# A change to a kernel

A Trainium2 kernel in Tile for eight cores. Each change is traced through the code before it is run; then its result is given, and at the end why.

## The inputs

From the reference program:

~~~python
kernel_name = 'mk_recurrent_d2_jaxref_r8_69b37c'
~~~

The reference program's inputs, by name, type and shape, before any split over the cores:

~~~text
L0_attn_x: bfloat16 [8, 512, 128]
L0_attn_Wq: bfloat16 [128, 128]
L0_attn_bq: bfloat16 [128]
L0_attn_Wk: bfloat16 [128, 128]
L0_attn_bk: bfloat16 [128]
L0_attn_Wv: bfloat16 [128, 128]
L0_attn_bv: bfloat16 [128]
L0_ffn_gate: bfloat16 [128, 8]
L0_ffn_W1: bfloat16 [8, 128, 256]
L0_ffn_b1: bfloat16 [8, 256]
L0_ffn_W2: bfloat16 [8, 256, 128]
L0_ffn_b2: bfloat16 [8, 128]
L1_attn_norm_w: bfloat16 [128]
L1_attn_in_proj_w: bfloat16 [512, 128]
L1_attn_conv_w: bfloat16 [256, 4]
L1_attn_conv_b: bfloat16 [256]
L1_attn_x_proj_w: bfloat16 [40, 256]
L1_attn_dt_proj_w: bfloat16 [256, 8]
L1_attn_dt_proj_b: bfloat16 [256]
L1_attn_A_log: bfloat16 [256, 16]
L1_attn_D: bfloat16 [256]
L1_attn_out_proj_w: bfloat16 [128, 256]
L1_ffn_centroids: bfloat16 [8, 128]
L1_ffn_gamma: bfloat16 [8, 128]
L1_ffn_beta: bfloat16 [8, 128]
L1_ffn_W1: bfloat16 [8, 512, 128]
L1_ffn_b1: bfloat16 [8, 512]
L1_ffn_W2: bfloat16 [8, 128, 512]
L1_ffn_b2: bfloat16 [8, 128]
~~~

## The kernel

This version passes the check below.

~~~python
import concourse.bass as bass
from concourse import mybir
from concourse.masks import make_identity
from contextlib import ExitStack
F32 = mybir.dt.float32
BF = mybir.dt.bfloat16
HF = mybir.dt.float16
AF = mybir.ActivationFunctionType
OP = mybir.AluOpType
AX = mybir.AxisListType
EPS = 1e-5
NEG = -1.0e30
T, D, TB = 512, 128, 4
E0, H0 = 8, 256
E1, F1 = 8, 512
DI, NS = 256, 16
def input_shard_spec():
    return {"L0_attn_x": (("core_a", "core_b", "hbm"), None, None)}
def kernel(tc, ins, outs):
    nc = tc.nc
    V, S, G, PE, SP = nc.vector, nc.scalar, nc.gpsimd, nc.tensor, nc.sync
    out = outs[0]
    with ExitStack() as ctx:
        cst = ctx.enter_context(tc.tile_pool(name="cst", bufs=1))
        wk = ctx.enter_context(tc.tile_pool(name="wk", bufs=1))
        rot = ctx.enter_context(tc.tile_pool(name="rot", bufs=4))
        pp = ctx.enter_context(tc.tile_pool(name="pp", bufs=1, space=bass.MemoryType.PSUM))
        flip, solo = [0], [False]
        def ps(name, tag=None, shape=(128, 512), dt=F32):
            if tag is None:
                flip[0] += 1
                tag = "pa" if solo[0] or flip[0] % 2 else "pb"
            bufs = {"pa": 3, "pb": 3, "acc": 2}[tag]
            return pp.tile(list(shape), dt, name=name, tag=tag, bufs=bufs)
        def sb(shape, dt, name, tag=None):
            return wk.tile(shape, dt, name=name, tag=tag or name)
        def con(shape, dt, name):
            return cst.tile(shape, dt, name=name)
        def mm(o, a, b, start=True, stop=True):
            PE.matmul(o, lhsT=a, rhs=b, start=start, stop=stop, skip_group_check=True)
        ctx.enter_context(tc.manual_schedule())
        S.preload_act_table_set("exp_and_others")
        wrm = con([128, T], BF, "wrm")
        V.memset(wrm[:], 0.0)
        def zpad(n, name, eng=V):
            t = con([128, n], BF, name)
            eng.memset(t[:], 0.0)
            return t
        vecs = zpad(128, "vecs")
        b20 = zpad(128, "b20")
        bvr = zpad(128, "bvr")
        idb = con([128, 128], BF, "idb")
        make_identity(nc, idb[:])
        cgb = zpad(128, "cgb")
        xpn = zpad(DI, "xpn")
        cbr = zpad(DI, "cbr")
        b11 = zpad(F1, "b11")
        b21 = zpad(128, "b21")
        nhalf = con([128, 4], F32, "nhalf")
        V.memset(nhalf[:], -0.5)
        xb = sb([128, TB, D], BF, "xb")
        gateb, wq, wkk, wv = con([128, E0], BF, "gateb"), con([128, 128], BF, "wq"), con([128, 128], BF, "wkk"), con([128, 128], BF, "wv")
        bqc = con([128, 1], BF, "bqc")
        w10 = con([128, E0, H0], BF, "w10")
        w20 = con([128, E0, 2, 128], BF, "w20")
        winp = con([128, 4, 128], BF, "winp")
        cwb = con([128, 2, 4], BF, "cwb")
        wout = con([128, DI], BF, "wout")
        dtp = con([128, 2, 8], BF, "dtp")
        alog = con([128, 2, NS], BF, "alog")
        w11t = con([128, 1, E1 * F1], BF, "w11t")
        w21t = con([128, 4, E1 * 128], BF, "w21t")
        SP.dma_start(out=xb[:].rearrange("p (h q) d -> p h (q d)", h=2), in_=ins["L0_attn_x"][0, :, :].rearrange("(h p q) d -> p h (q d)", h=2, q=2))
        S.dma_start(out=gateb[:], in_=ins["L0_ffn_gate"][:, :])
        SP.dma_start(out=wkk[:], in_=ins["L0_attn_Wk"][:, :])
        S.dma_start(out=wq[:], in_=ins["L0_attn_Wq"][:, :])
        S.dma_start(out=bqc[:], in_=ins["L0_attn_bq"][:].rearrange("(h o) -> h o", o=1))
        S.dma_start(out=wv[:], in_=ins["L0_attn_Wv"][:, :])
        G.dma_start(out=vecs[0:16, :], in_=ins["L0_ffn_b1"][:, :].rearrange("e (j h) -> (e j) h", h=128))
        G.dma_start(out=vecs[16:17, :], in_=ins["L1_attn_norm_w"][:].rearrange("(o h) -> o h", o=1))
        G.dma_start(out=vecs[17:19, :], in_=ins["L1_attn_dt_proj_b"][:].rearrange("(o h) -> o h", o=2))
        G.dma_start(out=vecs[19:21, :], in_=ins["L1_attn_D"][:].rearrange("(o h) -> o h", o=2))
        for q in range(2):
            SP.dma_start(out=w10[:, q * 4:q * 4 + 4, :], in_=ins["L0_ffn_W1"][q * 4:q * 4 + 4, :, :].rearrange("e d h -> d e h"))
        ones = con([128, T], BF, "ones")
        V.memset(ones[:], 1.0)
        SP.dma_start(out=bvr[0:1, :], in_=ins["L0_attn_bv"][:].rearrange("(o h) -> o h", o=1))
        SP.dma_start(out=cwb[:], in_=ins["L1_attn_conv_w"][:, :].rearrange("(i e) k -> e i k", e=128))
        SP.dma_start(out=cgb[0:8, :], in_=ins["L1_ffn_centroids"][:, :])
        SP.dma_start(out=cgb[8:16, :], in_=ins["L1_ffn_gamma"][:, :])
        SP.dma_start(out=cgb[16:24, :], in_=ins["L1_ffn_beta"][:, :])
        SP.dma_start(out=xpn[0:40, :], in_=ins["L1_attn_x_proj_w"][:, :])
        SP.dma_start(out=winp[:], in_=ins["L1_attn_in_proj_w"][:, :].rearrange("(i e) d -> e i d", e=128))
        SP.dma_start(out=dtp[:], in_=ins["L1_attn_dt_proj_w"][:, :].rearrange("(i e) k -> e i k", e=128))
        SP.dma_start(out=b20[0:8, :], in_=ins["L0_ffn_b2"][:, :])
        for q in range(2):
            SP.dma_start(out=w20[:, q * 4:q * 4 + 4, :, :], in_=ins["L0_ffn_W2"][q * 4:q * 4 + 4, :, :].rearrange("e (j h) d -> h e j d", h=128))
        SP.dma_start(out=wout[:], in_=ins["L1_attn_out_proj_w"][:, :])
        SP.dma_start(out=alog[:], in_=ins["L1_attn_A_log"][:, :].rearrange("(i e) k -> e i k", e=128))
        SP.dma_start(out=cbr[0:1, :], in_=ins["L1_attn_conv_b"][:].rearrange("(o h) -> o h", o=1))
        SP.dma_start(out=b11[0:8, :], in_=ins["L1_ffn_b1"][:, :])
        SP.dma_start(out=b21[0:8, :], in_=ins["L1_ffn_b2"][:, :])
        SP.dma_start_transpose(out=w11t[:], in_=ins["L1_ffn_W1"][:, :, :].rearrange("e f d -> (e f) d"))
        SP.dma_start_transpose(out=w21t[:], in_=ins["L1_ffn_W2"][:, :, :].rearrange("e d f -> (e d) f"))
        idh = con([128, 128], HF, "idh")
        G.tensor_copy(idh[:], idb[:])
        def warm(n, N=512):
            p = ps("pwarm", "pa" if solo[0] else "acc")
            for _ in range(n):
                mm(p[:, 0:N], wrm[:, 0:128], wrm[:, 0:N])
        warm(5)
        def stats(dst, src, nm, tbs):
            st = sb([128, len(tbs), 6], F32, nm + "st%d" % tbs[0])
            for k, t in enumerate(tbs):
                V.bn_stats(st[:, k, :], src[:, t, :])
            for k, t in enumerate(tbs):
                V.bn_aggr(dst[:, t, :], st[:, k, :])
        mv0 = sb([128, TB, 2], F32, "mv0")
        stats(mv0, xb, "l0", range(TB))
        r0 = sb([128, TB], F32, "r0")
        ve0 = sb([128, TB], F32, "ve0")
        V.tensor_scalar(ve0[:], mv0[:, :, 1], EPS, None, op0=OP.add)
        G.tensor_tensor(r0[:], ve0[:], nhalf[:], op=OP.pow)
        negi = con([128, 128], BF, "negi")
        G.tensor_scalar(negi[:], idb[:], NEG, 1.0, op0=OP.mult, op1=OP.mult)
        id2 = con([128, 128, 2], HF, "id2")
        G.tensor_copy(id2[:], idb[:].unsqueeze(2).to_broadcast([128, 128, 2]))
        pxr = ps("pxr")
        for t in range(TB):
            mm(pxr[:, t * 128:(t + 1) * 128], xb[:, t, :], idb[:])
        warm(3, 256)
        xtr = sb([128, T], BF, "xtr")
        S.copy(xtr[:], pxr[:])
        xn = sb([128, TB, D], HF, "xn")
        for t in range(TB):
            V.tensor_scalar(xn[:, t, :], xb[:, t, :], mv0[:, t, 0:1], r0[:, t:t + 1], op0=OP.subtract, op1=OP.mult)
        plg = ps("plg")
        for t in range(TB):
            mm(plg[:, t * 8:t * 8 + 8], xtr[:, t * 128:(t + 1) * 128], gateb[:])
        mm(plg[:, 32:40], ones[:, 0:128], gateb[:])
        pm = ps("pm")
        mm(pm[:, 0:128], wq[:], wkk[:])
        mm(pm[:, 128:129], wkk[:], bqc[:])
        mqk = con([128, 128], HF, "mqk")
        S.mul(mqk[:], pm[:, 0:128], 1.0 / 128)
        ccol = con([128, 1], F32, "ccol")
        S.mul(ccol[:], pm[:, 128:129], 1.0 / 128)
        warm(4, 256)
        pxt = ps("pxt")
        for t in range(TB):
            mm(pxt[:, t * 128:(t + 1) * 128], xn[:, t, :], idh[:])
        xnt = sb([128, T], HF, "xnt")
        S.copy(xnt[:, 0:256], pxt[:, 0:256])
        V.tensor_copy(xnt[:, 256:512], pxt[:, 256:512])
        pm2 = ps("pm2")
        mm(pm2[:, 256:384], wv[:], idb[:])
        mm(pm2[:, 384:512], vecs[:], idb[:])
        vcol = con([128, 24], F32, "vcol")
        V.tensor_copy(vcol[:], pm2[:, 384:408])
        wvt = con([128, 128], HF, "wvt")
        S.copy(wvt[:], pm2[:, 256:384])
        def b3(a):
            return a.unsqueeze(2).to_broadcast([128, TB, 8])
        def gating():
            lg = sb([128, TB, 8], F32, "lg")
            V.tensor_tensor(lg[:], plg[:, 32:40].unsqueeze(1).to_broadcast([128, TB, 8]), b3(mv0[:, :, 0]), op=OP.mult)
            V.tensor_tensor(lg[:], plg[:, 0:32].rearrange("p (t e) -> p t e", e=8), lg[:], op=OP.subtract)
            m1 = sb([128, TB], F32, "m1")
            V.tensor_reduce(m1[:], lg[:], axis=AX.X, op=OP.max)
            dl = sb([128, TB, 8], F32, "dl")
            V.tensor_tensor(dl[:], lg[:], b3(m1[:]), op=OP.subtract)
            V.tensor_tensor(dl[:], dl[:], b3(r0[:]), op=OP.mult)
            ex0 = sb([128, TB, 8], F32, "ex0")
            S.activation(ex0[:], dl[:], AF.Exp)
            eq = sb([128, TB, 8], F32, "eq")
            V.tensor_scalar(eq[:], dl[:], 0.0, NEG, op0=OP.is_ge, op1=OP.mult)
            V.tensor_tensor(eq[:], eq[:], dl[:], op=OP.add)
            m2 = sb([128, TB], F32, "m2")
            V.tensor_reduce(m2[:], eq[:], axis=AX.X, op=OP.max)
            mk = sb([128, TB, 8], F32, "mk")
            V.tensor_tensor(mk[:], dl[:], b3(m2[:]), op=OP.is_ge)
            yield
            V.tensor_tensor(mk[:], mk[:], ex0[:], op=OP.mult)
            ssum = sb([128, TB], F32, "ssum")
            V.tensor_reduce(ssum[:], mk[:], axis=AX.X, op=OP.add)
            zsum = sb([128, TB], F32, "zsum")
            V.tensor_reduce(zsum[:], ex0[:], axis=AX.X, op=OP.add)
            V.scalar_tensor_tensor(ssum[:], zsum[:], 1e-12, ssum[:], op0=OP.mult, op1=OP.max)
            V.reciprocal(ssum[:], ssum[:])
            V.tensor_tensor(wgt[:], mk[:], b3(ssum[:]), op=OP.mult)
            V.tensor_copy(wgp[:, :, 0:8], wgt[:])
            yield
        wgt = sb([128, TB, 8], F32, "wgt")
        wgp = sb([128, TB, 128], HF, "wgp")
        G.memset(wgp[:], 0.0)
        ohp = sb([128, TB, 128], HF, "ohp")
        amp = sb([128, TB, 128], HF, "amp")
        G.memset(ohp[:], 0.0)
        G.memset(amp[:], 0.0)
        cdg = con([128, 2, 4, 128], BF, "cdg")
        cw32 = con([128, 2, 4], F32, "cw32")
        G.tensor_copy(cw32[:], cwb[:])
        for i in range(2):
            for k in range(4):
                G.tensor_scalar(cdg[:, i, k, :], idb[:], cw32[:, i, k:k + 1], 1.0, op0=OP.mult, op1=OP.mult)
        ddg = con([128, 2, 128], HF, "ddg")
        for i in range(2):
            G.tensor_scalar(ddg[:, i, :], idb[:], vcol[:, 19 + i:20 + i], 0.5, op0=OP.mult, op1=OP.mult)
        cvw = con([128, 2, 4, 128], HF, "cvw")
        zw, wot = con([128, 2, 128], HF, "zw"), con([128, 2, 128], HF, "wot")
        xpt = con([128, 2, 128], HF, "xpt")
        dtpt = con([128, DI], BF, "dtpt")
        cgt = con([128, 24], F32, "cgt")
        centh = con([128, 8], BF, "centh")
        wdt = con([128, 2, DI], HF, "wdt")
        dtpp = con([128, 2, 128], BF, "dtpp")
        G.memset(dtpp[:], 0.0)
        G.tensor_copy(dtpp[:, :, 0:8], dtp[:])
        xpz = con([128, DI], BF, "xpz")
        G.memset(xpz[:], 0.0)
        G.tensor_copy(xpz[0:8, :], xpn[0:8, :])
        G.memset(xpt[:], 0.0)
        def prep1():
            for i in range(2):
                p = ps("pcw")
                mm(p[:], winp[:, i, :], cdg[:, i, :, :].rearrange("p k d -> p (k d)"))
                V.tensor_scalar(cvw[:, i, :, :].rearrange("p k d -> p (k d)"), p[:], vcol[:, 16:17], None, op0=OP.mult)
        def prep2():
            p = ps("pzw")
            for i in range(2):
                mm(p[:, i * 128:(i + 1) * 128], winp[:, 2 + i, :], idb[:])
                mm(p[:, 256 + i * 128:384 + i * 128], wout[:, i * 128:(i + 1) * 128], idb[:])
            S.mul(zw[:].rearrange("p i d -> p (i d)"), p[:, 0:256], vcol[:, 16:17])
            S.mul(wot[:].rearrange("p i d -> p (i d)"), p[:, 256:512], 0.5)
            p = ps("pxp")
            for i in range(2):
                mm(p[:, i * 128:(i + 1) * 128], xpn[:, i * 128:(i + 1) * 128], idb[:])
                mm(p[:, 256 + i * 128:384 + i * 128], dtpp[:, i, :], idb[:])
            S.copy(dtpt[:], p[:, 256:512])
            S.mul(xpt[:, :, 0:40], p[:, 0:256].rearrange("p (i d) -> p i d", d=128)[:, :, 0:40], 0.5)
        def prep3():
            p = ps("pwd")
            for i in range(2):
                mm(p[:, i * 256:(i + 1) * 256], xpz[:, i * 128:(i + 1) * 128], dtpt[:])
            S.mul(wdt[:].rearrange("p i d -> p (i d)"), p[:], 0.5)
        def prep0():
            p = ps("pcg")
            mm(p[:, 0:128], cgb[:], idb[:])
            V.tensor_copy(cgt[:], p[:, 0:24])
        nega = con([128, 2, NS], F32, "nega")
        a0 = sb([128, E0, 2, T], HF, "a0", "big")
        l1n = [0]
        DV = (6, 8, 9, 11, 12, 14)
        def l1(n, dve=()):
            for _ in range(n):
                k = l1n[0]
                l1n[0] += 1
                e, j = k // 2, k % 2
                p = ps("pu0")
                mm(p[:], w10[:, e, j * 128:(j + 1) * 128], xnt[:])
                bcol = vcol[:, k:k + 1]
                if k in dve:
                    V.tensor_scalar(a0[:, e, j, :], p[:], bcol, 0.0, op0=OP.add, op1=OP.max)
                else:
                    S.activation(a0[:, e, j, :], p[:], AF.Relu, bias=bcol)
        warm(3, 256)
        pg = ps("pg")
        mm(pg[:], mqk[:], xnt[:])
        gT = sb([128, T], HF, "gT")
        S.activation(gT[:], pg[:], AF.Identity, bias=ccol[:])
        gt = gating()
        next(gt)
        l1(2)
        nmx = sb([128, TB], BF, "nmx")
        for lb in range(TB):
            sl = slice(lb * 128, (lb + 1) * 128)
            p = ps("psc")
            mm(p[:], gT[:, sl], xnt[:], True, False)
            mm(p[:, sl], idb[:], negi[:], False, True)
            V.tensor_reduce(nmx[:, lb:lb + 1], p[:], axis=AX.X, op=OP.max, negate=True)
        pvv = ps("pvv")
        for t in range(TB):
            sl = slice(t * 128, (t + 1) * 128)
            mm(pvv[:, sl], xnt[:, sl], wvt[:], True, False)
            mm(pvv[:, sl], ones[:, 0:128], bvr[:], False, True)
        v1 = sb([128, TB, 129], HF, "v1")
        G.memset(v1[:, :, 128:129], 1.0)
        S.copy(v1[:, :, 0:128], pvv[:].rearrange("p (t d) -> p t d", d=128))
        prep0()
        G.tensor_copy(centh[:], cgt[:, 0:8])
        w11g = con([128, E1, F1], HF, "w11g")
        bet8 = con([128, E1, 128], BF, "bet8")
        G.memset(bet8[:], 0.0)
        for e in range(E1):
            G.tensor_copy(bet8[:, e, e:e + 1], cgt[:, 16 + e:17 + e])
        b1f = con([128, F1], HF, "b1f")
        for e in range(E1):
            G.tensor_scalar(w11g[:, e, :], w11t[:, 0, e * F1:(e + 1) * F1], cgt[:, 8 + e:9 + e], 1.0, op0=OP.mult, op1=OP.mult)
        l1(3)
        next(gt)
        pt = sb([128, TB, T], HF, "pt", "pt")
        for mb in range(TB):
            sl = slice(mb * 128, (mb + 1) * 128)
            p = ps("pst")
            mm(p[:], xnt[:, sl], gT[:], True, False)
            mm(p[:, sl], idb[:], negi[:], False, False)
            for lb in range(TB):
                mm(p[:, lb * 128:(lb + 1) * 128], nmx[:, lb:lb + 1].to_broadcast([128, 128]), idb[:], False, lb == TB - 1)
            S.activation(pt[:, mb, :], p[:], AF.Exp)
            l1(2, DV)
        l1(3, DV)
        pwt = ps("pwt")
        for t in range(TB):
            mm(pwt[:, t * 128:(t + 1) * 128], wgp[:, t, :], idh[:])
        wgT = sb([128, T], HF, "wgT")
        S.copy(wgT[:], pwt[:])
        rs = sb([128, TB], F32, "rs")
        att = sb([128, TB, D], F32, "att")
        def att_out(k):
            if True:
                pk = ps("patt")
                for q in range(2):
                    lb = 2 * k + q
                    for mb in range(TB):
                        mm(pk[:, q * 129:(q + 1) * 129], pt[:, mb, lb * 128:(lb + 1) * 128], v1[:, mb, :], mb == 0, mb == TB - 1)
                pv3 = pk[:, 0:258].rearrange("p (t d) -> p t d", d=129)
                V.reciprocal(rs[:, 2 * k:2 * k + 2], pv3[:, :, 128])
                for q in range(2):
                    lb = 2 * k + q
                    V.tensor_scalar(att[:, lb, :], pv3[:, q, 0:128], rs[:, lb:lb + 1], 0.5, op0=OP.mult, op1=OP.mult)
        pmoe = ps("pmoe", "acc")
        x1 = sb([128, TB, D], F32, "x1")
        mv1 = sb([128, TB, 2], F32, "mv1")
        va = sb([128, TB], F32, "va")
        rr = sb([128, TB], F32, "rr")
        hn = sb([128, TB, D], HF, "hn")
        hnt = sb([128, T + 4], HF, "hnt")
        G.memset(hnt[:, 0:4], 0.0)
        hnr = hnt[:, 4:T + 4].rearrange("p (h c q) -> p h q c", h=2, q=2)
        th0 = sb([128, T], F32, "th0")
        pend = []
        def acc_flush(keep=0):
            while len(pend) > keep:
                t, hf, yw = pend.pop(0)
                sl = slice(t * 128, (t + 1) * 128)
                for e4 in range(4):
                    mm(pmoe[:, sl], idh[:], yw[:, e4, :], False, hf == 1 and e4 == 3)
        def moe0_tb(t, hook=None):
            sl = slice(t * 128, (t + 1) * 128)
            mm(pmoe[:, sl], wgT[:, sl], b20[:], t == 0, False)
            for hf in range(2):
                p = ps("py0")
                for e4 in range(4):
                    e = hf * 4 + e4
                    for j in range(2):
                        mm(p[:, e4 * 128:(e4 + 1) * 128], a0[:, e, j, sl], w20[:, e, j, :], j == 0, j == 1)
                acc_flush(1)
                if hook is not None and hf == 1:
                    hook()
                yw = rot.tile([128, 4, 128], HF, name="yw")
                if hf == 0:
                    V.tensor_tensor(yw[:], p[:].rearrange("p (e d) -> p e d", d=128),
                                    wgt[:, t, hf * 4:hf * 4 + 4].unsqueeze(2).to_broadcast([128, 4, 128]), op=OP.mult)
                else:
                    for e4 in range(4):
                        S.mul(yw[:, e4, :], p[:, e4 * 128:(e4 + 1) * 128], wgt[:, t, 4 + e4:5 + e4])
                pend.append((t, hf, yw))
        ve1 = sb([128, TB], F32, "ve1")
        rho = sb([128, TB], F32, "rho")
        xn1 = sb([128, TB, D], HF, "xn1")
        def x1_half(k):
            cs = slice(k * 256, (k + 1) * 256)
            ts = slice(2 * k, 2 * k + 2)
            S.activation(th0[:, cs], pmoe[:, cs], AF.Tanh, scale=0.5)
            xv = x1[:, ts, :].rearrange("p t d -> p (t d)")
            V.scalar_tensor_tensor(xv, th0[:, cs], 1.0, pmoe[:, cs], op0=OP.add, op1=OP.mult)
            V.tensor_tensor(xv, xv, att[:, ts, :].rearrange("p t d -> p (t d)"), op=OP.mult)
            V.tensor_tensor(xv, xv, xb[:, ts, :].rearrange("p t d -> p (t d)"), op=OP.add)
            stats(mv1, x1, "l1", [2 * k, 2 * k + 1])
            V.tensor_scalar(va[:, ts], mv1[:, ts, 1], 1.0 + EPS, EPS * EPS, op0=OP.mult, op1=OP.add)
            G.tensor_tensor(rr[:, ts], va[:, ts], nhalf[:, ts], op=OP.pow)
        def rho_both():
            G.tensor_scalar(ve1[:], mv1[:, :, 1], EPS, 1.0, op0=OP.add, op1=OP.mult)
            G.tensor_tensor(rho[:], ve1[:], nhalf[:], op=OP.pow)
            G.tensor_tensor(rho[:], rho[:], va[:], op=OP.mult)
            G.tensor_tensor(rho[:], rho[:], rr[:], op=OP.mult)
        def xn1_all():
            for t in range(TB):
                G.tensor_scalar(xn1[:, t, :], hn[:, t, :], rho[:, t:t + 1], 1.0, op0=OP.mult, op1=OP.mult)
        def hn_half(k):
            for t in (2 * k, 2 * k + 1):
                V.tensor_scalar(hn[:, t, :], x1[:, t, :], mv1[:, t, 0:1], rr[:, t:t + 1], op0=OP.subtract, op1=OP.mult)
        pht = [None]
        def ht_half(k):
            pht[0] = ps("pht")
            for t in (2 * k, 2 * k + 1):
                mm(pht[0][:, t * 128:(t + 1) * 128], hn[:, t, :], idh[:])
            S.copy(hnr[:, k, :, :], pht[0][:, k * 256:(k + 1) * 256].rearrange("p (b c) -> p b c", b=2))
        K = 256
        x1f = x1[:].rearrange("p t d -> p (t d)")
        xi, pdt, pcb, pzz, zth, cls, R = {}, {}, {}, {}, {}, {}, {}
        zs = sb([128, 2, T], HF, "zs")
        dlt = sb([128, 2, T], F32, "dlt")
        du = sb([128, 2, T], HF, "du")
        dut = sb([128, TB, DI], HF, "dut")
        bt = sb([128, 8, TB, 2], HF, "bt")
        bd = sb([128, 8, TB, 128, 2], HF, "bd", "big")
        crep = sb([128, NS, T], HF, "crep")
        mrep = sb([128, E1, T], HF, "mrep")
        oht = sb([128, T], HF, "oht")
        mx = sb([128, TB], F32, "mx")
        al = sb([128, TB], F32, "al")
        am = sb([128, TB, 8], F32, "am")
        amT = sb([128, T], HF, "amT")
        c40 = con([128, 1], F32, "c40")
        G.memset(c40[:], 40.0)
        def hs(k):
            return slice(k * K, (k + 1) * K)
        def front_a(k):
            p = ps("pz")
            for i in range(2):
                mm(p[:, i * K:(i + 1) * K], zw[:, i, :], hnt[:, 4 + k * K:4 + k * K + K])
            zth[k] = sb([128, 2 * K], HF, "zth%d" % k)
            S.activation(zth[k][:], p[:], AF.Tanh, scale=0.5)
            pzz[k] = p
            xi[k] = sb([128, 2, K], HF, "xi%d" % k)
            for i in range(2):
                p = ps("pxi", "pb")
                for c in range(4):
                    mm(p[:, 0:K], cvw[:, i, c, :], hnt[:, 1 + c + k * K:1 + c + k * K + K], c == 0, False)
                mm(p[:, 0:K], cbr[:, i * 128:(i + 1) * 128], ones[:, 0:K], False, True)
                th = rot.tile([128, K], F32, name="th")
                S.activation(th[:], p[:, 0:K], AF.Tanh, scale=0.5)
                V.scalar_tensor_tensor(xi[k][:, i, :], th[:], 1.0, p[:, 0:K], op0=OP.add, op1=OP.mult)
        def zcopy(k):
            zcopy_a(k)
            zcopy_b(k)
        def zcopy_a(k):
            zsb = sb([128, 2 * K], HF, "zsb%d" % k)
            S.copy(zsb[:], pzz[k][:])
            R["zsb", k] = zsb
        def zcopy_b(k):
            zsb = R["zsb", k]
            o = zs[:, :, hs(k)]
            z2 = zsb[:].rearrange("p (i c) -> p i c", i=2)
            G.tensor_tensor(o, zth[k][:].rearrange("p (i c) -> p i c", i=2), z2, op=OP.mult)
            G.tensor_tensor(o, o, z2, op=OP.add)
        def front_b(k):
            p = ps("pdt", "acc")
            for i in range(2):
                for j in range(2):
                    mm(p[:, i * K:(i + 1) * K], wdt[:, j, i * 128:(i + 1) * 128], xi[k][:, j, :], j == 0, j == 1)
            pdt[k] = p
            p = ps("pcb")
            for i in range(2):
                mm(p[:, 0:K], xpt[:, i, :], xi[k][:, i, :], i == 0, i == 1)
            for b in range(2):
                for i in range(2):
                    mm(p[:, K + b * 16:K + b * 16 + 16], xi[k][:, i, b * 128:(b + 1) * 128], xpt[:, i, 8:24], i == 0, i == 1)
            pcb[k] = p
        def softplus_a(k, i):
            cl = rot.tile([128, K], F32, name="cl")
            V.tensor_scalar(cl[:], pdt[k][:, i * K:(i + 1) * K], vcol[:, 17 + i:18 + i], 40.0, op0=OP.add, op1=OP.min)
            cls[k, i] = cl
        def softplus_e(k, i):
            S.activation(cls[k, i][:], cls[k, i][:], AF.Exp)
        def softplus_l(k, i):
            S.activation(cls[k, i][:], cls[k, i][:], AF.Ln, bias=1.0)
        cdr = nc.dram_tensor("cdr", [2, NS, K], HF)
        mdr = nc.dram_tensor("mdr", [2, E1, K], HF)
        def c_out(k):
            csb = sb([128, K], HF, "csb%d" % k)
            S.copy(csb[0:40, :], pcb[k][0:40, 0:K])
            SP.dma_start(out=cdr[k, :, :], in_=csb[24:40, :])
        def c_rep(k, q):
            SP.dma_start(out=crep[:, q * 8:(q + 1) * 8, hs(k)], in_=cdr[k, q * 8:(q + 1) * 8, :].partition_broadcast(128))
        def m_rep(k):
            SP.dma_start(out=mrep[:, :, hs(k)], in_=mdr[k, :, :].partition_broadcast(128))
        def b_out(k):
            V.tensor_copy(bt[:, :, 2 * k:2 * k + 2, :], pcb[k][:, K:K + 32].rearrange("p (b a c) -> p a b c", b=2, c=2))
        def mk_bd(sp, eng=V):
            eng.tensor_tensor(bd[:, sp, :, :, :], id2[:].unsqueeze(1).to_broadcast([128, TB, 128, 2]),
                            bt[:, sp, :, :].unsqueeze(2).to_broadcast([128, TB, 128, 2]), op=OP.mult)
        def delta(k, i):
            V.scalar_tensor_tensor(dlt[:, i, hs(k)], pdt[k][:, i * K:(i + 1) * K], vcol[:, 17 + i:18 + i], cls[k, i][:], op0=OP.add, op1=OP.max)
            V.scalar_tensor_tensor(du[:, i, hs(k)], dlt[:, i, hs(k)], 0.5, xi[k][:, i, :], op0=OP.mult, op1=OP.mult)
        def dut_t(k, i):
            p = ps("pdu")
            for b in range(2):
                t = 2 * k + b
                mm(p[:, b * 128:(b + 1) * 128], du[:, i, t * 128:(t + 1) * 128], idh[:])
            S.copy(dut[:, 2 * k:2 * k + 2, i * 128:(i + 1) * 128], p[:, 0:K].rearrange("p (t d) -> p t d", d=128))
        def route_a1(k):
            R["psc", k] = ps("psc1")
            for b in range(2):
                mm(R["psc", k][:, b * 8:b * 8 + 8], hnr[:, k, b, :], centh[:])
        def route_a2(k):
            ts = slice(2 * k, 2 * k + 2)
            sc = R["psc", k][:, 0:16].rearrange("p (t e) -> p t e", e=8)
            V.tensor_reduce(mx[:, ts], sc, axis=AX.X, op=OP.max)
            V.tensor_tensor(ohp[:, ts, 0:8], sc, mx[:, ts].unsqueeze(2).to_broadcast([128, 2, 8]), op=OP.is_ge)
        def route_b(k):
            p = ps("poh")
            for b in range(2):
                mm(p[:, b * 128:(b + 1) * 128], ohp[:, 2 * k + b, :], idh[:])
            S.copy(oht[:, hs(k)].rearrange("p (c b) -> p b c", b=2), p[:, 0:K].rearrange("p (b c) -> p b c", b=2))
            SP.dma_start(out=mdr[k, :, :], in_=oht[0:8, hs(k)])
        def chain_r():
            V.tensor_tensor(al[:], rho[:], mx[:], op=OP.mult)
            V.tensor_scalar(al[:], al[:], -1.0, 80.0, op0=OP.mult, op1=OP.min)
            yield
            S.activation(al[:], al[:], AF.Exp)
            yield
            yield
            V.tensor_scalar(al[:], al[:], 1.0, None, op0=OP.add)
            V.reciprocal(al[:], al[:])
            V.tensor_tensor(am[:], ohp[:, :, 0:8], b3(al[:]), op=OP.mult)
            V.tensor_copy(amp[:, :, 0:8], am[:])
            yield
            yield
            p = ps("pam")
            for t in range(TB):
                mm(p[:, t * 128:(t + 1) * 128], amp[:, t, :], idh[:])
            S.copy(amT[:], p[:])
        def chain_f():
            softplus_l(0, 1)
            softplus_a(1, 1)
            yield
            softplus_e(1, 1)
            softplus_l(1, 1)
            delta(0, 1)
            yield
            dut_t(0, 1)
            yield
            delta(1, 1)
            yield
            dut_t(1, 1)
        def b1fold():
            p = ps("pb1")
            for e in range(E1):
                mm(p[:], bet8[:, e, :], w11t[:, 0, e * F1:(e + 1) * F1], e == 0, False)
                if e == 1:
                    yield
            mm(p[:], idb[:], b11[:], False, True)
            S.copy(b1f[:], p[:])
        def chain_m():
            xm = sb([128, E1, T], HF, "xm")
            a1 = sb([128, 4, T], HF, "a1")
            def mask(k, e):
                V.tensor_tensor(xm[:, e:e + 2, hs(k)], hnt[:, 4 + k * K:4 + k * K + K].unsqueeze(1).to_broadcast([128, 2, K]),
                                mrep[:, e:e + 2, hs(k)], op=OP.mult)
            def layer1(k):
                for f2 in range(2):
                    p = ps("pu1")
                    for g in range(2):
                        f = f2 * 2 + g
                        o = p[:, g * K:(g + 1) * K]
                        for e in range(E1):
                            mm(o, w11g[:, e, f * 128:(f + 1) * 128], xm[:, e, hs(k)], e == 0, False)
                            if g * 8 + e in (5, 11):
                                yield
                        mm(o, b1f[:, f * 128:(f + 1) * 128], oht[:, hs(k)], False, True)
                    S.activation(a1[:, f2 * 2:f2 * 2 + 2, hs(k)], p[:].rearrange("p (f c) -> p f c", f=2), AF.Relu)
                    yield
            mask(0, 0)
            mask(0, 2)
            yield
            mask(0, 4)
            mask(0, 6)
            yield
            n = 0
            for _ in layer1(0):
                n += 1
                if n in (1, 2):
                    mask(1, 4 * n - 4)
                    mask(1, 4 * n - 2)
                yield
            acc = ps("pffn", "acc")
            a1r = a1[:].rearrange("p f (h c q) -> p f h q c", h=2, q=2)
            pend = []
            def flush(keep):
                while len(pend) > keep:
                    t, hf, yw = pend.pop(0)
                    for e4 in range(4):
                        mm(acc[:, t * 128:(t + 1) * 128], idh[:], yw[:, e4, :], False, hf == 1 and e4 == 3)
            for t in range(TB):
                sl = slice(t * 128, (t + 1) * 128)
                if t == 2:
                    for _ in layer1(1):
                        yield
                for hf in range(2):
                    p = ps("py1")
                    for f in range(4):
                        mm(p[:], a1r[:, f, t // 2, t % 2, :], w21t[:, f, hf * 512:(hf + 1) * 512], f == 0, f == 3)
                        if f == 1:
                            flush(1)
                            yield
                    if hf == 0:
                        mm(acc[:, sl], amT[:, sl], b21[:], t == 0, False)
                        mm(acc[:, sl], idh[:], xn1[:, t, :], False, False)
                    yw = rot.tile([128, 4, 128], HF, name="yw")
                    for e4 in range(4):
                        S.mul(yw[:, e4, :], p[:, e4 * 128:(e4 + 1) * 128], am[:, t, hf * 4 + e4:hf * 4 + e4 + 1])
                    pend.append((t, hf, yw))
                    yield
            flush(1)
            yield
            flush(0)
            yield
            sg = sb([128, T], F32, "sg")
            S.activation(sg[:], acc[:], AF.Relu, bias=c40[:])
            S.activation(sg[:], sg[:], AF.Exp, scale=-1.0, bias=c40[:])
            yield
            S.activation(sg[:], sg[:], AF.Ln, bias=1.0)
            S.activation(sg[:], sg[:], AF.Exp, scale=-1.0)
            yield
            yield
            g1 = sb([128, T], F32, "g1")
            V.tensor_tensor(g1[:], acc[:], sg[:], op=OP.mult)
            R["g1"] = g1
        pbs, das, hcs, py = {}, {}, {}, {}
        N = 2 * NS
        yz = sb([128, 2, T], HF, "yz")
        yzr = yz[:].rearrange("p i (h c q) -> p i h q c", h=2, q=2)
        def stage_a(u):
            i, s_ = divmod(u, NS)
            da = rot.tile([128, T], F32, name="da", bufs=5)
            S.activation(da[:], dlt[:, i, :], AF.Exp, scale=nega[:, i, s_:s_ + 1])
            das[u] = da
        def stage_b(u):
            i, s_ = divmod(u, NS)
            pb = ps("pb", "pb")
            for t in range(TB):
                mm(pb[:, t * 128:(t + 1) * 128], dut[:, t, i * 128:(i + 1) * 128], bd[:, s_ // 2, t, :, s_ % 2])
            pbs[u] = pb
        def stage_s(u):
            i, s_ = divmod(u, NS)
            h = rot.tile([128, T], HF, name="h", bufs=6)
            V.tensor_tensor_scan(h[:], das.pop(u)[:], pbs.pop(u)[:], 0.0, op0=OP.mult, op1=OP.add)
            hc = rot.tile([128, T], HF, name="hc", bufs=8)
            (V if u == N - 1 else G).tensor_tensor(hc[:], h[:], crep[:, s_, :], op=OP.mult)
            hcs[u] = hc
        def stage_y(u):
            i, s_ = divmod(u, NS)
            if s_ == 0:
                py[i] = ps("py", "acc")
                for k in range(2):
                    mm(py[i][:, hs(k)], ddg[:, i, :], xi[k][:, i, :], k == 0, False)
            mm(py[i][:], idh[:], hcs.pop(u)[:], False, s_ == NS - 1)
        every, mine = {}, {}
        for k in range(2):
            every[k] = sb([128, 8, K], BF, "every%d" % k)
            mine[k] = sb([128, K], BF, "mine%d" % k)
        prep1()
        moe0_tb(0)
        att_out(0)
        att_out(1)
        moe0_tb(1)
        prep2()
        moe0_tb(2, lambda: x1_half(0))
        prep3()
        moe0_tb(3)
        hn_half(0)
        acc_flush()
        solo[0] = True
        ht_half(0)
        bf = b1fold()
        next(bf)
        x1_half(1)
        S.activation(nega[:], alog[:], AF.Exp)
        V.tensor_scalar(nega[:], nega[:], -1.0, None, op0=OP.mult)
        front_a(0)
        for _ in bf:
            pass
        route_a1(0)
        zcopy(0)
        hn_half(1)
        front_b(0)
        ht_half(1)
        route_a2(0)
        route_b(0)
        c_out(0)
        m_rep(0)
        c_rep(0, 0)
        c_rep(0, 1)
        rho_both()
        softplus_a(0, 0)
        softplus_a(0, 1)
        softplus_e(0, 0)
        softplus_e(0, 1)
        b_out(0)
        front_a(1)
        S.preload_act_table_set("natural_log_exp_and_others")
        softplus_l(0, 0)
        route_a1(1)
        warm(3, 256)
        route_a2(1)
        front_b(1)
        softplus_a(1, 0)
        b_out(1)
        c_out(1)
        softplus_e(1, 0)
        softplus_l(1, 0)
        route_b(1)
        c_rep(1, 0)
        m_rep(1)
        c_rep(1, 1)
        zcopy_a(1)
        for q in (2, 4, 6):
            mk_bd(q, G)
        warm(8, 256)
        mk_bd(0)
        delta(0, 0)
        dut_t(0, 0)
        warm(4, 256)
        delta(1, 0)
        stage_a(0)
        dut_t(1, 0)
        stage_a(1)
        LAG, AHEAD = 4, 3
        stage_b(0)
        stage_b(1)
        mk_bd(1)
        stage_a(2)
        stage_b(2)
        chains = [chain_f(), chain_r(), chain_m()]
        m_from = 0
        with tc.collective(replica_groups=[list(range(8))], shared_outs=[every[0][:], every[1][:]], sems=2) as cc:
            for u in range(N):
                stage_s(u)
                if u in (2, 6, 10):
                    mk_bd(u // 2 + 2)
                if u == 12:
                    zcopy_b(1)
                if u + AHEAD < N:
                    stage_a(u + AHEAD)
                if u >= 1:
                    next(chains[0], None)
                if u >= 3:
                    next(chains[1], None)
                if u >= m_from:
                    next(chains[2], None)
                    if u >= 7 and u % 3 == 1:
                        next(chains[2], None)
                if u < 2:
                    warm(4, 256)
                if u == 6:
                    xn1_all()
                if u - LAG >= 0:
                    stage_y(u - LAG)
                if u - LAG == NS:
                    V.tensor_tensor(yz[:, 0, :], py[0][:], zs[:, 0, :], op=OP.mult)
                if u + AHEAD < N:
                    stage_b(u + AHEAD)
            for _ in chains[2]:
                pass
            po = ps("po", "pb")
            for t in range(TB):
                sl = slice(t * 128, (t + 1) * 128)
                mm(po[:, sl], idh[:], xn1[:, t, :], t == 0, False)
                mm(po[:, sl], yzr[:, 0, t // 2, t % 2, :], wot[:, 0, :], False, False)
            for u in range(N - LAG, N):
                stage_y(u)
            x1f = x1[:].rearrange("p t d -> p (t d)")
            x2 = sb([128, T], F32, "x2")
            for k in range(2):
                V.tensor_tensor(yz[:, 1, hs(k)], py[1][:, hs(k)], zs[:, 1, hs(k)], op=OP.mult)
            for k in range(2):
                for b in range(2):
                    t = 2 * k + b
                    mm(po[:, t * 128:(t + 1) * 128], yzr[:, 1, k, b, :], wot[:, 1, :], False, True)
                V.tensor_tensor(x2[:, hs(k)], po[:, hs(k)], R["g1"][:, hs(k)], op=OP.mult)
                V.tensor_tensor(mine[k][:], x2[:, hs(k)], x1f[:, hs(k)], op=OP.add)
                cc.remote_dma_broadcast_einops(every[k][:], mine[k][:], remote_sem=cc.sems[k], repeat="R p f -> S p R f")
                cc.wait_inc(cc.sems[k], 16, acquire=[every[k][:]])
            for k in range(2):
                SP.dma_start(out=out[:, k * K:(k + 1) * K, :].rearrange("r (p q) d -> p r (q d)", q=2), in_=every[k][:])
~~~

## The check

Each version is built for the chip and then run in the instruction-level simulator with its race detector on. The run must end, and the outputs must be finite and agree with the reference within bounds. A version can fail by a data race, a semaphore race, a deadlock, NaN or inf, wrong values, a read of memory that it has not written, or a refusal by the build. The simulator fills memory that was never written with NaN and refuses most reads of bytes that still belong to an earlier tile. Tile gives a tile its slot at its first write; tiles of one tag take their slots in the order in which the code first writes them, while other ready work may be reordered; a deadlock over slots is found when the kernel is built.

## Change 1, to the kernel above

~~~diff
--- before.py
+++ after.py
@@ -416,13 +416,8 @@
         G.memset(c40[:], 40.0)
         def hs(k):
             return slice(k * K, (k + 1) * K)
-        def front_a(k):
-            p = ps("pz")
-            for i in range(2):
-                mm(p[:, i * K:(i + 1) * K], zw[:, i, :], hnt[:, 4 + k * K:4 + k * K + K])
-            zth[k] = sb([128, 2 * K], HF, "zth%d" % k)
-            S.activation(zth[k][:], p[:], AF.Tanh, scale=0.5)
-            pzz[k] = p
+        ths = {}
+        def conv(k):
             xi[k] = sb([128, 2, K], HF, "xi%d" % k)
             for i in range(2):
                 p = ps("pxi", "pb")
@@ -431,20 +426,27 @@
                 mm(p[:, 0:K], cbr[:, i * 128:(i + 1) * 128], ones[:, 0:K], False, True)
                 th = rot.tile([128, K], F32, name="th")
                 S.activation(th[:], p[:, 0:K], AF.Tanh, scale=0.5)
-                V.scalar_tensor_tensor(xi[k][:, i, :], th[:], 1.0, p[:, 0:K], op0=OP.add, op1=OP.mult)
-        def zcopy(k):
-            zcopy_a(k)
-            zcopy_b(k)
-        def zcopy_a(k):
-            zsb = sb([128, 2 * K], HF, "zsb%d" % k)
-            S.copy(zsb[:], pzz[k][:])
-            R["zsb", k] = zsb
-        def zcopy_b(k):
-            zsb = R["zsb", k]
-            o = zs[:, :, hs(k)]
-            z2 = zsb[:].rearrange("p (i c) -> p i c", i=2)
-            G.tensor_tensor(o, zth[k][:].rearrange("p (i c) -> p i c", i=2), z2, op=OP.mult)
-            G.tensor_tensor(o, o, z2, op=OP.add)
+                ths[k, i] = th, p
+        def xi_v(k, i):
+            th, p = ths[k, i]
+            V.scalar_tensor_tensor(xi[k][:, i, :], th[:], 1.0, p[:, 0:K], op0=OP.add, op1=OP.mult)
+        def chain_z():
+            for k in range(2):
+                p = ps("pz")
+                for i in range(2):
+                    mm(p[:, i * K:(i + 1) * K], zw[:, i, :], hnt[:, 4 + k * K:4 + k * K + K])
+                zsb = rot.tile([128, 2 * K], HF, name="zsb", bufs=2)
+                zr = rot.tile([128, 2 * K], F32, name="zr", bufs=2)
+                S.mul(zsb[:], p[:], 2.0)
+                S.activation(zr[:], p[:], AF.Relu, bias=c40[:])
+                yield
+                S.activation(zr[:], zr[:], AF.Exp, scale=-1.0, bias=c40[:])
+                yield
+                S.activation(zr[:], zr[:], AF.Ln, bias=1.0)
+                yield
+                S.activation(zr[:], zr[:], AF.Exp, scale=-1.0)
+                G.tensor_tensor(zs[:, :, hs(k)], zr[:].rearrange("p (i c) -> p i c", i=2), zsb[:].rearrange("p (i c) -> p i c", i=2), op=OP.mult)
+                yield
         def front_b(k):
             p = ps("pdt", "acc")
             for i in range(2):
@@ -470,7 +472,7 @@
         mdr = nc.dram_tensor("mdr", [2, E1, K], HF)
         def c_out(k):
             csb = sb([128, K], HF, "csb%d" % k)
-            S.copy(csb[0:40, :], pcb[k][0:40, 0:K])
+            V.tensor_copy(csb[0:40, :], pcb[k][0:40, 0:K])
             SP.dma_start(out=cdr[k, :, :], in_=csb[24:40, :])
         def c_rep(k, q):
             SP.dma_start(out=crep[:, q * 8:(q + 1) * 8, hs(k)], in_=cdr[k, q * 8:(q + 1) * 8, :].partition_broadcast(128))
@@ -478,9 +480,11 @@
             SP.dma_start(out=mrep[:, :, hs(k)], in_=mdr[k, :, :].partition_broadcast(128))
         def b_out(k):
             V.tensor_copy(bt[:, :, 2 * k:2 * k + 2, :], pcb[k][:, K:K + 32].rearrange("p (b a c) -> p a b c", b=2, c=2))
-        def mk_bd(sp, eng=V):
-            eng.tensor_tensor(bd[:, sp, :, :, :], id2[:].unsqueeze(1).to_broadcast([128, TB, 128, 2]),
-                            bt[:, sp, :, :].unsqueeze(2).to_broadcast([128, TB, 128, 2]), op=OP.mult)
+        def mk_bd(sp, eng=V, ts=slice(0, TB), n=TB):
+            eng.tensor_tensor(bd[:, sp, ts, :, :], id2[:].unsqueeze(1).to_broadcast([128, n, 128, 2]),
+                              bt[:, sp, ts, :].unsqueeze(2).to_broadcast([128, n, 128, 2]), op=OP.mult)
+        def bd_half(sp, k, eng=V):
+            mk_bd(sp, eng, slice(2 * k, 2 * k + 2), 2)
         def delta(k, i):
             V.scalar_tensor_tensor(dlt[:, i, hs(k)], pdt[k][:, i * K:(i + 1) * K], vcol[:, 17 + i:18 + i], cls[k, i][:], op0=OP.add, op1=OP.max)
             V.scalar_tensor_tensor(du[:, i, hs(k)], dlt[:, i, hs(k)], 0.5, xi[k][:, i, :], op0=OP.mult, op1=OP.mult)
@@ -503,7 +507,7 @@
             p = ps("poh")
             for b in range(2):
                 mm(p[:, b * 128:(b + 1) * 128], ohp[:, 2 * k + b, :], idh[:])
-            S.copy(oht[:, hs(k)].rearrange("p (c b) -> p b c", b=2), p[:, 0:K].rearrange("p (b c) -> p b c", b=2))
+            V.tensor_copy(oht[:, hs(k)].rearrange("p (c b) -> p b c", b=2), p[:, 0:K].rearrange("p (b c) -> p b c", b=2))
             SP.dma_start(out=mdr[k, :, :], in_=oht[0:8, hs(k)])
         def chain_r():
             V.tensor_tensor(al[:], rho[:], mx[:], op=OP.mult)
@@ -536,10 +540,10 @@
             yield
             dut_t(1, 1)
         def b1fold():
-            p = ps("pb1")
+            p = ps("pb1", "pb")
             for e in range(E1):
                 mm(p[:], bet8[:, e, :], w11t[:, 0, e * F1:(e + 1) * F1], e == 0, False)
-                if e == 1:
+                if e in (1, 5):
                     yield
             mm(p[:], idb[:], b11[:], False, True)
             S.copy(b1f[:], p[:])
@@ -568,12 +572,7 @@
             mask(0, 4)
             mask(0, 6)
             yield
-            n = 0
             for _ in layer1(0):
-                n += 1
-                if n in (1, 2):
-                    mask(1, 4 * n - 4)
-                    mask(1, 4 * n - 2)
                 yield
             acc = ps("pffn", "acc")
             a1r = a1[:].rearrange("p f (h c q) -> p f h q c", h=2, q=2)
@@ -602,6 +601,9 @@
                     for e4 in range(4):
                         S.mul(yw[:, e4, :], p[:, e4 * 128:(e4 + 1) * 128], am[:, t, hf * 4 + e4:hf * 4 + e4 + 1])
                     pend.append((t, hf, yw))
+                    if t == 0:
+                        mask(1, 4 * hf)
+                        mask(1, 4 * hf + 2)
                     yield
             flush(1)
             yield
@@ -660,84 +662,89 @@
         moe0_tb(2, lambda: x1_half(0))
         prep3()
         moe0_tb(3)
+        S.activation(nega[:], alog[:], AF.Exp)
         hn_half(0)
         acc_flush()
         solo[0] = True
+        x1_half(1)
         ht_half(0)
         bf = b1fold()
         next(bf)
-        x1_half(1)
-        S.activation(nega[:], alog[:], AF.Exp)
+        conv(0)
         V.tensor_scalar(nega[:], nega[:], -1.0, None, op0=OP.mult)
-        front_a(0)
+        xi_v(0, 0)
+        hn_half(1)
+        next(bf)
+        xi_v(0, 1)
+        ht_half(1)
+        route_a1(0)
+        conv(1)
+        S.preload_act_table_set("natural_log_exp_and_others")
+        front_b(0)
+        route_a2(0)
+        xi_v(1, 0)
+        xi_v(1, 1)
+        rho_both()
+        softplus_a(0, 0)
+        softplus_e(0, 0)
+        softplus_l(0, 0)
+        route_b(0)
+        front_b(1)
+        c_out(0)
+        b_out(0)
+        bd_half(0, 0)
+        bd_half(1, 0)
+        for q in (2, 4, 6):
+            bd_half(q, 0, G)
+        softplus_a(1, 0)
+        softplus_e(1, 0)
+        softplus_l(1, 0)
+        c_out(1)
+        b_out(1)
+        c_rep(0, 0)
+        c_rep(1, 0)
+        m_rep(0)
+        for q in (2, 4, 6):
+            bd_half(q, 1, G)
+        route_a1(1)
         for _ in bf:
             pass
-        route_a1(0)
-        zcopy(0)
-        hn_half(1)
-        front_b(0)
-        ht_half(1)
-        route_a2(0)
-        route_b(0)
-        c_out(0)
-        m_rep(0)
-        c_rep(0, 0)
-        c_rep(0, 1)
-        rho_both()
-        softplus_a(0, 0)
-        softplus_a(0, 1)
-        softplus_e(0, 0)
-        softplus_e(0, 1)
-        b_out(0)
-        front_a(1)
-        S.preload_act_table_set("natural_log_exp_and_others")
-        softplus_l(0, 0)
-        route_a1(1)
-        warm(3, 256)
-        route_a2(1)
-        front_b(1)
-        softplus_a(1, 0)
-        b_out(1)
-        c_out(1)
-        softplus_e(1, 0)
-        softplus_l(1, 0)
-        route_b(1)
-        c_rep(1, 0)
-        m_rep(1)
-        c_rep(1, 1)
-        zcopy_a(1)
-        for q in (2, 4, 6):
-            mk_bd(q, G)
         warm(8, 256)
-        mk_bd(0)
         delta(0, 0)
         dut_t(0, 0)
-        warm(4, 256)
+        bd_half(0, 1)
         delta(1, 0)
+        bd_half(1, 1)
         stage_a(0)
         dut_t(1, 0)
         stage_a(1)
+        route_a2(1)
+        softplus_a(0, 1)
+        softplus_e(0, 1)
         LAG, AHEAD = 4, 3
         stage_b(0)
         stage_b(1)
-        mk_bd(1)
         stage_a(2)
         stage_b(2)
-        chains = [chain_f(), chain_r(), chain_m()]
+        route_b(1)
+        c_rep(0, 1)
+        c_rep(1, 1)
+        m_rep(1)
+        chains = [chain_f(), chain_r(), chain_m(), chain_z()]
         m_from = 0
         with tc.collective(replica_groups=[list(range(8))], shared_outs=[every[0][:], every[1][:]], sems=2) as cc:
             for u in range(N):
                 stage_s(u)
                 if u in (2, 6, 10):
                     mk_bd(u // 2 + 2)
-                if u == 12:
-                    zcopy_b(1)
                 if u + AHEAD < N:
                     stage_a(u + AHEAD)
                 if u >= 1:
                     next(chains[0], None)
                 if u >= 3:
                     next(chains[1], None)
+                if u >= 8:
+                    next(chains[3], None)
                 if u >= m_from:
                     next(chains[2], None)
                     if u >= 7 and u % 3 == 1:
~~~

### Trace

1. Hunks in order.
- `front_a` becomes `conv(k)` (tiles `pxi` on tag "pb", `th` on rot) and `xi_v(k, i)`. `zcopy*` become the generator `chain_z`, with `pz` on "pa" and new rot tags `zsb`, `zr` of 2 bufs each. Tiles `zth0/1` and `zsb0/1` go.
- `c_out` and `route_b` copy out of PSUM on V.
- `mk_bd` gains a range of t, and `bd_half` is added.
- `b1fold` takes "pb" and yields at e 1 and 5.
- `mask(1, ..)` moves from `layer1(0)` to t==0 of the second layer.
- The driver is reordered, with `chains[3]` advanced from u=8.

2. Names. Are removed names still called? `front_a`, `zcopy` and `zcopy_b(1)` at u==12 are all deleted from the driver. `c40`, `K`, `hs` and `zs` exist before `chain_z` runs. `ths` is filled by `conv` before each `xi_v(k, i)`. No dangling name.

3. Space, in bytes per partition, small tiles rounded to 32. The cst pool holds about 54688: w10 and w20 4096 each, w11t, w21t and w11g 8192 each, cdg, cvw and bet8 2048 each, and the rest. The wk pool without zth and zsb holds about 111392: big 16384, crep 16384, mrep and xm 8192 each, every 8192, pt, dlt and a1 4096 each, and the rest. Rot: yw 4096, th 4096, cl 4096, da 10240, h 6144, hc 8192, zsb 2048, zr 4096, total 43008. The sum is 209088. The Trainium skill's SBUF page leaves about 208 KiB, 212992, after the descriptor scratch. About 3.8 KiB remain, and the old total was 207040. It fits, though not with much to spare.

4. Hidden state `hnt`. `conv(0)` reads `hnt[:, 1+c : 257+c]` for c 0..3, columns 1..259. Columns 0..3 are memset and `ht_half(0)` writes 4..259 before it. `conv(1)` reads 257..515 after `ht_half(1)`, which follows `hn_half(1)`, which follows `x1_half(1)`. Every byte is written first.

5. Tag "pb" around `b1fold`. Does the open `pb1` plus `conv` exhaust three slots? `pb1` is open and `conv(0)` takes the other two. `conv(1)` needs two more, and `xi_v(0, 0)` and `xi_v(0, 1)` are issued on V before it. Those need only `pxi` and `th`, both earlier. PE thus waits on V work that waits on nothing later. `for _ in bf` completes `pb1`, and `S.copy(b1f[:], p[:])` frees it before `stage_b(0)`. No cycle arises. In the loop `stage_b(u + AHEAD)` keeps three alive, each freed by `stage_s`.

6. Tag "pa" before the loop: pht0, pht1, psc1(0), pcb0, poh0, pcb1, psc1(1), pwarm, pdu, pdu, poh1. At poh0 only pcb0 is pending on a later reader. At pcb1, poh0's V copy has already been issued. At psc1(1), `c_out(0)`, `b_out(0)`, `c_out(1)` and `b_out(1)` have all been issued. psc1(1) stays open until `route_a2(1)`, after `dut_t(1, 0)`, which leaves two slots for pwarm and the two pdu tiles; pdu(0)'s reader is issued at once. Even if the second pdu were to wait on psc1(1), `route_a2(1)` on V needs only the earlier matmuls and V's earlier `delta(1, 0)` and `bd_half(1, 1)`, none of which needs that pdu. No loop closes.

7. Tag "acc". pdt0 and pdt1 follow pmoe, whose last reader `x1_half(1)` is already issued. pdt0 ends at `delta(0, 1)`, u=2; pdt1 at `delta(1, 1)`, u=4. `py[0]` is first written at u=4 in `stage_y(0)`, after both. pffn's first write comes at u=8. `py[1]` at u=20 is as before.

8. `pz` in the loop. At u=8 and u=12 one "pa" slot is needed. Each of `pu1` and `py1` can be open across a yield, but `chain_m` holds only one unfinished tile at a time, and older ones have their readers issued. `pz` is read by the two S instructions right after it. It is a third tile at most.

9. `zs` timing. `chain_z` yields at u=8,9,10 and 11 (zs half 0 written on G at 11), then 12..15 (half 1 at 15). The first reader is `V.tensor_tensor(yz[:, 0, :], py[0][:], zs[:, 0, :], ..)` at u-4==16, so u=20. The write is five trips earlier.

10. `zs` value. The old value was (tanh(z/2)+1)·z = 2z·sigmoid(z). New: relu(z+40), then exp(40-relu) = exp(-max(z,-40)), then ln(1+e), then exp(-) = sigmoid(z), times `zsb` = 2z. These are equal. At z=-40 exp(40) is about 2e17, finite in fp32. G reads SBUF only, fp32 and fp16 mixed.

11. Activation tables. `Tanh` occurs last in `conv(1)`, ahead of `S.preload_act_table_set("natural_log_exp_and_others")`. Afterwards only Exp, Ln, Relu, `S.mul` and copies follow. The Trainium skill's ScalarE page says that set holds exp and ln, with relu and copy in every set. `nega` Exp runs earlier, and its negation on V precedes `stage_a(0)`.

12. `softplus` and `cl`. Four `cl` tiles in order (0,0), (1,0), (0,1), (1,1) fill four bufs. `softplus_e(0, 1)` precedes `chain_f`'s `softplus_l(0, 1)` at u=1. `delta(0, 0)` and `delta(1, 0)` both precede `stage_a(0)`, which reads all 512 columns.

13. `bd`. The half forms have shapes `[128, 2, 128, 2]` from `bt[:, sp, ts, :]` = [128,2,2]; the broadcasts agree. Half 0 follows `b_out(0)`, half 1 follows `b_out(1)`. Sp 0 and 1 are complete before `stage_b(0)` and `stage_b(2)`; sp 2, 4, 6 are complete on G; sp 3 is made at u=2 and read at u=3, sp 5 at u=6 and read at u=7, sp 7 at u=10 and read at u=11. The "big" slot passes from `a0` after `moe0_tb(3)`, long issued.

14. `crep` and `mrep`. `c_rep(0, 0)` and `c_rep(1, 0)` follow both `c_out` calls; q=1 follows before the loop. `m_rep(0)` follows `route_b(0)` and `m_rep(1)` follows `route_b(1)`. The DRAM write and read go through the same two tensors in program order, ordered by Tile.

15. `mask(1, ..)`. At t==0, hf 0 makes experts 0..3 and hf 1 makes 4..7. `layer1(1)` starts at t==2. All eight are present. `chain_m`'s pace is unchanged: `layer1(0)` has six yields over u=2..7, and the second `next` at u=7 stops at f==1. `amT` is written by `chain_r` at u=8, ahead of `chain_m`'s use in that trip.

16. V copies. `V.tensor_copy(csb[0:40, :], pcb[k][0:40, 0:K])` reads fp32 PSUM and writes fp16 SBUF with one PSUM input, which is allowed. `oht` writes fp16 SBUF with step 2, also legal.

17. Weighing. Slots, order, values and space close. The riskiest new access is the G write of `zs` from `zr` and `zsb`, closed by `if u >= 8: next(chains[3], None)`, which finishes at u=15 before the reader at u=20. The second risk is the three-slot "pb" phase, closed by the `xi_v(0, ..)` calls issued before `conv(1)`. The forecast is a pass.

Verdict before the run: it passes the check (chance of passing: 86 in 100).

### Result

The version passed the check.

## Why change 1 passed

A near version deadlocked:

~~~text
concourse.bass_interp.DeadlockException: Deadlock detected!
Tile poh_806 (needed by I-807, InstMatmult from kernel.py::40) is waiting for a slot of tag 'pa' of pool 'pp' (bufs=3); all of that tag's slots are held by pb1_716, pcb_775, pcb_799.
If the tiles on a line above must be live at the same time, raise bufs= for their tag or give some of them another tag.
Core 0, ins I-808, InstMatmult from kernel.py::40 deadlocked waiting for instruction I-807, InstMatmult from kernel.py::40 to start in instruction I-808
Core 0, ins I-809, InstTensorCopy from kernel.py::510 deadlocked waiting for instruction I-807, InstMatmult from kernel.py::40 to complete in instruction I-809
[cut]
~~~

From that version to this one:

~~~diff
--- before.py
+++ after.py
@@ -541,5 +541,5 @@
             dut_t(1, 1)
         def b1fold():
-            p = ps("pb1")
+            p = ps("pb1", "pb")
             for e in range(E1):
                 mm(p[:], bet8[:, e, :], w11t[:, 0, e * F1:(e + 1) * F1], e == 0, False)
@@ -689,8 +689,10 @@
         softplus_e(0, 0)
         softplus_l(0, 0)
+        route_b(0)
         front_b(1)
-        route_b(0)
         c_out(0)
         b_out(0)
+        bd_half(0, 0)
+        bd_half(1, 0)
         for q in (2, 4, 6):
             bd_half(q, 0, G)
@@ -711,6 +713,7 @@
         delta(0, 0)
         dut_t(0, 0)
+        bd_half(0, 1)
         delta(1, 0)
-        mk_bd(0)
+        bd_half(1, 1)
         stage_a(0)
         dut_t(1, 0)
@@ -733,6 +736,6 @@
             for u in range(N):
                 stage_s(u)
-                if u in (0, 2, 6, 10):
-                    mk_bd(u // 2 + 2 if u else 1)
+                if u in (2, 6, 10):
+                    mk_bd(u // 2 + 2)
                 if u + AHEAD < N:
                     stage_a(u + AHEAD)
~~~

The weak place is tag "pa", which has 3 bufs, between `front_b(0)` and `route_a1(1)`. PE and V each issue in order, so a PE write that waits for a slot must not depend on a V read queued behind that write's own reader.

The near version's message names the holders: `pb1_716`, `pcb_775` and `pcb_799`, while `poh_806` waits. There `front_b(1)` stood before `route_b(0)`. V's next instruction was the `oht` copy (I-809, waiting on I-807). The readers that free the first pcb, `c_out(0)` and `b_out(0)`, came after that copy. pb1 could only be freed after the later `for _ in bf`, whose matmuls stood behind I-807 on PE. So no slot could come free.

Two lines break this. `p = ps("pb1", "pb")` takes pb1 off "pa", and `route_b(0)` now precedes `front_b(1)`, so poh finds a slot and its copy on V frees that slot ahead of the second pcb. Either line alone likely suffices (not run). On "pb", pb1 and the two `conv(0)` tiles fill the tag, and the `xi_v(0, ..)` calls precede `conv(1)`.

The original kernel kept pb1 on "pa" but finished `bf` before `front_b(0)`. The rule comes from the message and the code.

On a chip. No chip run of this version is shown, and a pass in the simulator leaves that open.

The trace in hindsight. The forecast was right. Step 6 decided it: "At poh0 only pcb0 is pending on a later reader", and at the second pcb the V copy of poh0 is already issued. Step 5 closed the cost of moving pb1 to "pb". Recounted: cst 54688, wk 111392 and rot 43008 make 209088, leaving about 3,700 of about 212,800. `chain_z` ends at u=15 before the read at u=20, and pffn is first written at u=8. The pass settles the slot order and the space in the build, and the values in the simulator. Step 14's ordering through `cdr` and `mdr` rested on Tile's tracking, which no printed line shows; the run reported no race there.

To carry over. When a reorder of the driver leaves a PSUM tile open across other blocks, list that tag's holders at each first write and check that one holder's last reader is queued ahead of the reader of the tile that waits.
